# A change to a kernel

A Trainium2 kernel in raw Bass. Each change is traced through the code before it is run; then its result is given, and at the end why.

## The inputs

The reference program's inputs, by name, type and shape:

~~~text
L0_attn_z: float32 [4, 1024, 128]
L0_attn_ln_scale: float32 [128]
L0_attn_ln_bias: float32 [128]
L0_attn_w_qkv: float32 [128, 384]
L0_attn_w_proj: float32 [128, 128]
L0_attn_b_proj: float32 [128]
L0_ffn_W_r: float32 [128, 128]
L0_ffn_W_k: float32 [128, 128]
L0_ffn_W_v: float32 [128, 128]
L0_ffn_mu_r: float32 [128]
L0_ffn_mu_k: float32 [128]
L1_attn_W_attn: float32 [128, 384]
L1_attn_W_proj: float32 [128, 128]
L1_ffn_Wg: float32 [8, 128]
L1_ffn_W1: float32 [8, 128, 512]
L1_ffn_b1: float32 [8, 512]
L1_ffn_W2: float32 [8, 512, 128]
L1_ffn_b2: float32 [8, 128]
~~~

## The kernel

This version passes the check below. Parts that the changes do not touch are left out, as marked.

~~~python
import concourse.bass as bass
from concourse import mybir
from contextlib import ExitStack
F32 = mybir.dt.float32
BF16 = mybir.dt.bfloat16
I32 = mybir.dt.int32
ALU = mybir.AluOpType
ACT = mybir.ActivationFunctionType
AX = mybir.AxisListType
P = 128
B, T, D, H, HD = 4, 1024, 128, 16, 8
NT = B * T // P
TB = T // P
EPS = 1e-5
ATT_SCALE = float(HD) ** -0.5
NPART = 3
ROWS = NPART * NPART * HD
KROWS = 96
HQ = 4
QUADS = B * H // HQ
LM = 64
PAIRS = H // 2
NPAIR = B * PAIRS
# ... lines 24 to 29 stand in the diff
class Link:
    def __init__(self, eng, sem, turn=None, per=0, start=0):
        self.eng, self.sem, self.turn, self.per, self.n = eng, sem, turn, per, start
    def __call__(self, ins):
        self.n += 1
        ins.then_inc(self.sem, 1)
        self.eng.wait_ge(self.sem, self.n if self.turn is None else self.turn * self.per + self.n)
    def end(self):
        assert self.n == self.per, self.n
def at(turn, per, k):
    return turn * per + k
def over_last(ap, n):
    return ap.unsqueeze(2).broadcast_to([ap.shape[0], ap.shape[1], n])
class Program:
    pass
def make(nc, ctx, ins):
    g = Program()
    g.nc = nc
    (g.x_in, g.ln_scale, g.ln_bias, g.w_qkv, g.w_proj, g.b_proj, g.W_r, g.W_k, g.W_v, g.mu_r, g.mu_k,
     g.W_attn, g.W_proj, g.Wg, g.W1, g.b1, g.W2, g.b2, g.out) = ins
    g.sb = lambda name, shape, dt=F32: ctx.enter_context(nc.sbuf_tensor(name, shape, dt))
# ... lines 51 to 64 stand in the diff
    g.wproj0 = g.sb("wproj0", [P, P])
    g.wrT = g.sb("wrT", [P, P])
    g.wkT = g.sb("wkT", [P, P])
# ... lines 68 to 70 left out
    g.wgT = g.sb("wgT", [P, E])
    g.b1T = g.sb("b1T", [P, E * HC])
# ... lines 73 to 75 left out
    g.mask4 = g.sb("mask4", [P, 4])
    g.headmask = g.sb("headmask", [P, H])
    g.q_ops = g.dram("q_ops", [QUADS, HQ, ROWS + NPART, T], BF16)
# ... lines 79 to 86 stand in the diff
def setup(g, ctx):
    nc, sem = g.nc, g.sem
    with ExitStack() as mem:
        raw = mem.enter_context(nc.sbuf_tensor("w_raw", [P, 3 * D], F32))
        wrkv = mem.enter_context(nc.sbuf_tensor("wrkv_raw", [P, 3, D], F32))
        wg = mem.enter_context(nc.sbuf_tensor("wg_raw", [E, D], F32))
        b1raw = mem.enter_context(nc.sbuf_tensor("b1_raw", [E * HC, P], F32))
        zeros = mem.enter_context(nc.sbuf_tensor("zeros", [P, NPART * T // 2], F32))
    with nc.Block() as block:
        @block.sync
        def _(sp):
            xin = g.x_in.rearrange("b (n p) d -> p (b n) d", p=P)
            for b in range(B):
                sp.dma_start(g.X[:, b * TB:(b + 1) * TB, :], xin[:, b * TB:(b + 1) * TB, :])\
                  .then_inc(sem("setup_moved"), 16)
            for i, w in enumerate((g.W_r, g.W_k, g.W_v)):
                sp.dma_start(wrkv[:, i, :], w[:, :]).then_inc(sem("w_loaded"), 16)
            sp.dma_start(wg[:, :], g.Wg[:, :]).then_inc(sem("w_loaded"), 16)
            sp.dma_start(b1raw[:, :], g.b1.rearrange("e (c p) -> (e c) p", p=P)).then_inc(sem("w_loaded"), 16)
            sp.dma_start(raw[:, :], g.w_qkv[:, :]).then_inc(sem("w_loaded"), 16)
            sp.dma_start(g.wproj0[:, :], g.w_proj[:, :]).then_inc(sem("setup_moved"), 16)
            sp.dma_start(g.wqkv1[:, :], g.W_attn[:, :]).then_inc(sem("setup_moved"), 16)
            sp.dma_start(g.wproj1[:, :], g.W_proj[:, :]).then_inc(sem("setup_moved"), 16)
            sp.dma_start(g.bproj[:, :], g.b_proj.rearrange("(a n) -> a n", a=1).broadcast_to([P, D]))\
              .then_inc(sem("setup_moved"), 16)
            for i, v in enumerate((g.ln_scale, g.ln_bias, g.mu_r, g.mu_k)):
                sp.dma_start(g.cols[:, i:i + 1], v.rearrange("(p a) -> p a", a=1))\
                  .then_inc(sem("w_loaded"), 16)
            sp.wait_ge(sem("zeros_set"), 1)
            sp.dma_start(g.q_ops.rearrange("q h r t -> (q h) r t")[:, ROWS:ROWS + NPART, :],
                         zeros[0:QUADS * HQ, 0:NPART * T // 2].bitcast(BF16).rearrange("p (r t) -> p r t", r=NPART))\
              .then_inc(sem("setup_moved"), 16)
            sp.wait_ge(sem("setup_moved"), 16 * (B + 4 + 1))
        @block.gpsimd
        def _(pool):
            link = Link(pool, sem("pool_step"))
            link(nc.gpsimd.memset(g.ident[:, :], 0.0))
            nc.gpsimd.affine_select(out=g.ident[:, :], in_=g.ident[:, :], compare_op=ALU.not_equal, fill=1.0,
                                    base=0, pattern=[[-1, P]], channel_multiplier=1).then_inc(sem("ident_set"), 1)
            link(nc.gpsimd.memset(g.headmask[:, :], float(LM) / T))
            link(nc.gpsimd.affine_select(out=g.headmask[:, :], in_=g.headmask[:, :], compare_op=ALU.is_ge,
                                         fill=0.0, base=0, pattern=[[-HD, H]], channel_multiplier=1))
            link(nc.gpsimd.affine_select(out=g.headmask[:, :], in_=g.headmask[:, :], compare_op=ALU.is_ge,
                                         fill=0.0, base=HD - 1, pattern=[[HD, H]], channel_multiplier=-1))
            nc.gpsimd.memset(zeros[:, :], 0.0).then_inc(sem("zeros_set"), 1)
            pool.wait_ge(sem("zeros_set"), 1)
            nc.gpsimd.memset(g.eps_pow[:, :], -0.5)
            g.pool_steps = link.n
        @block.vector
        def _(dve):
            dve.wait_ge(sem("zeros_set"), 1)
            link = Link(dve, sem("dve_step"))
            link(nc.vector.reduce_sum(g.mask4[:, :], g.headmask[:, :].rearrange("p (j i) -> p i j", i=4), AX.X))
            nc.vector.tensor_scalar(g.mask4[:, :], g.mask4[:, :], float(T) / LM, None, ALU.mult)
            dve.wait_ge(sem("w_loaded"), 16 * 10)
            for c in range(3):
                nc.vector.tensor_copy(g.wqkv0[:, c, :], raw[:, :].rearrange("p (n c) -> p n c", c=3)[:, :, c])
            nc.vector.tensor_scalar(g.cols[:, 4:6], g.cols[:, 2:4], -1.0, 1.0, ALU.mult, ALU.add)
            dve.wait_ge(sem("wT_ready"), 1)
            for i, dst in enumerate((g.wrT, g.wkT, g.wvT)):
                nc.vector.tensor_copy(dst[:, :], g.ps[:, i * P:(i + 1) * P])
            nc.vector.tensor_copy(g.wgT[:, :], g.ps[:, 3 * P:3 * P + E])
            nc.vector.tensor_copy(g.b1T[:, :], g.bank(1)[:, 0:E * HC])
            g.dve_steps = link.n
        @block.tensor
        def _(pe):
            pe.wait_ge(sem("ident_set"), 1)
            pe.wait_ge(sem("w_loaded"), 16 * 10)
            for i in range(3):
                nc.tensor.transpose(g.ps[:, i * P:(i + 1) * P], wrkv[:, i, :], g.ident[:, :])
            nc.tensor.transpose(g.ps[:, 3 * P:3 * P + E], wg[:, :], g.ident[0:E, 0:E])
            nc.tensor.transpose(g.bank(1)[:, 0:E * HC], b1raw[:, :], g.ident[0:E * HC, 0:E * HC])\
              .then_inc(sem("wT_ready"), 1)
# ... lines 160 to 162 left out
        last = nc.tensor.matmul(dst[:, t * n:(t + 1) * n], lhs[:, t * P:(t + 1) * P], rhs, start=True, stop=True)
# ... lines 164 to 166 left out
        last = nc.tensor.matmul(dst[:, j * BANK:(j + 1) * BANK], lhs, rhs[:, j * BANK:(j + 1) * BANK],
                                start=True, stop=True)
# ... lines 169 to 178 left out
def layer0_inputs(g):
    nc, sem = g.nc, g.sem
    with ExitStack() as mem:
        sb = lambda name, shape, dt=F32: mem.enter_context(nc.sbuf_tensor(name, shape, dt))
# ... lines 183 to 200 left out
        sg = sb("a_sg", [P, T])
# ... lines 202 to 210 left out
    with nc.Block() as block:
        @block.vector
        def _(dve):
            def norm(n, part, before=True):
                link = Link(dve, sem("a_norm"), n, NORM_LINKS, (0, 3, 5, 7)[part])
# ... lines 216 to 220 left out
                elif part == 1:
                    link(nc.vector.tensor_tensor(sq[:, :, :], xc[:, :, :], xc[:, :, :], ALU.mult))
                    link(nc.vector.reduce_sum(ss8, sq[:, :, :], AX.X))
                    nc.vector.tensor_scalar(v8, ss8, 1.0 / D, EPS, ALU.mult, ALU.add).then_inc(sem("a_var"), 1)
                elif part == 2:
# ... lines 226 to 233 left out
                    nc.vector.tensor_scalar(v28, t8, 1.0 / D, EPS, ALU.mult, ALU.add).then_inc(sem("a_var"), 1)
# ... lines 235 to 239 left out
            def batch(b, before, more):
                link = Link(dve, sem("a_dve"), b, 2)
                dve.wait_ge(sem("a_xnT"), at(b, 1, 1))
                for j, dst in enumerate((xrT, xkT)):
                    link(nc.vector.tensor_scalar(tmp[:, :], xnT[:, 0:T], g.cols[:, 4 + j:5 + j], None, ALU.mult))
                    nc.vector.scalar_tensor_tensor(dst[:, :], xnT[:, 1:T + 1], g.cols[:, 2 + j:3 + j], tmp[:, :],
                                                   ALU.mult, ALU.add).then_inc(sem("a_shifted"), 1)
# ... lines 247 to 283 left out
        def _(pool):
            nc.gpsimd.memset(vs[:, :, :, HD:2 * HD], 1.0).then_inc(sem("a_const"), 1)
            with pool.Fori(0, B) as b:
                pool.wait_ge(sem("a_var"), at(b, 2, 1))
                nc.gpsimd.tensor_tensor(rstd8, v8, g.eps_pow[:, :], ALU.pow).then_inc(sem("a_rstd"), 1)
                pool.wait_ge(sem("a_var"), at(b, 2, 2))
                nc.gpsimd.tensor_tensor(r28, v28, g.eps_pow[:, :], ALU.pow).then_inc(sem("a_rstd"), 1)
                pool.wait_ge(sem("a_xn"), at(b, 1, 1))
                nc.gpsimd.tensor_tensor(g.XN[:, bass.ds(b * TB, TB), :], xnb[:, :, :],
                                        g.bproj[:, :].unsqueeze(1).broadcast_to([P, TB, D]), ALU.add)\
                  .then_inc(sem("a_xn_kept"), 1)
        @block.scalar
        def _(act):
            def batch(b, before, more):
                act.wait_ge(sem("a_T_ps"), at(b, 2, 1))
                act.activation(xnT[:, 1:T + 1], D0, ACT.Copy).then_inc(sem("a_xnT"), 1)
# ... lines 300 to 302 left out
                for j, src in enumerate((D2, D3)):
# ... lines 304 to 306 left out
                    act.activation(part[j][0][:, :], src, ACT.Copy).then_inc(sem("a_part1"), 1)
                if before:
                    act.wait_ge(sem("a_stored1"), b * (16 * 2 * NPART))
                for j in range(2):
                    act.wait_ge(sem("a_res"), at(b, 2, j + 1))
                    act.activation(part[j][1][:, :], res[j][:, :], ACT.Copy).then_inc(sem("a_part2"), 1)
# ... lines 313 to 317 left out
                act.activation(vs[:, :, :, 0:HD].rearrange("p h n d -> p n h d"),
                               D0.rearrange("p (n h d) -> p n h d", h=H, d=HD), ACT.Copy).then_inc(sem("a_vs"), 1)
                act.wait_ge(sem("a_r"), at(b, 1, 1))
                act.activation(rg[:, :], D1, ACT.Sigmoid).then_inc(sem("a_sigr"), 1)
                act.wait_ge(sem("a_prod"), at(b, 1, 1))
                act.activation(sg[:, :], pr[:, :], ACT.Sigmoid).then_inc(sem("a_sigp"), 1)
            all_batches(act, batch)
        @block.tensor
        def _(pe):
# ... lines 327 to 354 left out
        def _(sp):
            def batch(b, before, more):
                for i in range(NPART):
                    sp.wait_ge(sem(f"a_part{i + 1}"), at(b, 2, 2))
                    for j, ops in enumerate((g.q_ops, g.k_ops)):
                        for m in range(NPART):
                            r = NPART * i + m if j == 0 else NPART * m + i
                            dst = ops[bass.ds(b * (H // HQ), H // HQ), :, r * HD:(r + 1) * HD, :]
                            sp.dma_start(dst.rearrange("q h d t -> (q h) d t"), part[j][i][:, :])\
                              .then_inc(sem(f"a_stored{i}"), 16)
                sp.wait_ge(sem("a_vs"), at(b, 1, 1))
                sp.wait_ge(sem("a_const"), 2)
                sp.dma_start(g.v_ops[bass.ds(b * (H // HQ), H // HQ), :, :, :].rearrange("q p h n -> p q h n"),
                             vs[:, :, :, :].rearrange("p (q h) n c -> p q h (n c)", q=H // HQ))\
                  .then_inc(sem("a_v_stored"), 16)
            all_batches(sp, batch)
            for i in range(NPART):
                sp.wait_ge(sem(f"a_stored{i}"), 16 * 2 * NPART * B)
            sp.wait_ge(sem("a_v_stored"), 16 * B)
SLOTS = 3
UNITS = 32
GROUPS = UNITS // 2
MAXES = 64
ITEMS = MAXES + 1
LATE = 4
# ... lines 380 to 385 stand in the diff
        sb = lambda name, shape, dt=F32: mem.enter_context(nc.sbuf_tensor(name, shape, dt))
        q = [sb(f"b_q{c}", [KROWS, HQ, T], BF16) for c in range(SLOTS)]
        k = [sb(f"b_k{c}", [KROWS, HQ, T], BF16) for c in range(SLOTS)]
        v = [sb(f"b_v{c}", [P, HQ * P + 2 * HD]) for c in range(SLOTS)]
        ex = sb("b_exp_ring", [P, E_RING, 2, BANK])
        acc = sb("b_acc", [P, 2, BANK])
        mx = sb("b_mx", [P, MAXES])
        m = sb("b_m", [P, HQ * TB])
# ... lines 394 to 400 stand in the diff
    last_quad = lambda j, c: isinstance(j, int) and j * SLOTS + c == QUADS - 1
    beyond = lambda j, c: isinstance(j, int) and j * SLOTS + c >= QUADS
    through = lambda u: ITEMS + (u + 1 + LEAD) * ITEMS // UNITS
# ... lines 404 to 414 left out
    with nc.Block() as block:
        @block.vector
        def _(dve):
# ... lines 418 to 421 left out
            nc.vector.memset(credit[:, 4:5], 0.0).then_inc(sem("b_exp_done"), 2)
            def item(j, n, c, block):
# ... lines 424 to 426 left out
                if block is not None:
                    if (n % ITEMS, block) == (LATE + 1, LATE) and isinstance(j, int) and j * SLOTS + c == 0:
                        nc.vector.memset(credit[:, 5:6], 0.0).then_inc(sem("b_max_done"), 1)
# ... lines 430 to 441 left out
                link = Link(dve, sem("b_dve"), j, 3 * SLOTS, 3 * c)
# ... lines 443 to 457 left out
        def _(act):
            def evacuate(j, half):
# ... lines 460 to 462 left out
                act.activation(acc[:, s, :], AV, ACT.Copy).then_inc(sem("b_acc"), 1)
            def quad(j, c, carry, flush):
                for u in range(UNITS):
# ... lines 466 to 469 left out
                    act.activation(ex[:, n % E_RING, :, :], g.bank(b, 2).rearrange("p (h t) -> p h t", h=2),
                                   ACT.Exp, scale=ATT_SCALE).then_inc(sem("b_exp_done"), 1)
# ... lines 472 to 483 left out
        def _(pe):
# ... lines 485 to 512 left out
            def quad(j, c, carry, flush):
                s = c % SLOTS
                for u in range(UNITS):
                    n = UNITS * c + u
                    half, kb, pair = u // 16, u // 2 % TB, u % 2
# ... lines 518 to 539 left out
            with pe.Fori(0, LOOPED) as j:
# ... lines 541 to 544 left out
        @block.gpsimd
        def _(pool):
            nc.gpsimd.memset(credit[:, 0:1], 0.0).then_inc(sem("b_av"), 3)
            nc.gpsimd.memset(credit[:, 1:2], 0.0).then_inc(sem("b_acc"), 1)
# ... lines 549 to 554 stand in the diff
                one = bass.ds(quad, 1)
                sp.dma_start(q[c][0:ROWS + NPART, :, :], g.q_ops[one, :, :, :].rearrange("a h r t -> (a r) h t"))\
                  .then_inc(sem(f"b_loaded{c}"), 16)
                sp.dma_start(k[c][0:ROWS, :, :], g.k_ops[one, :, :, :].rearrange("a h r t -> (a r) h t"))\
# ... lines 559 to 561 left out
            def store_maxima(j, c):
                n = ITEMS * (c + 1) + (1 if last_quad(j, c) else LATE + 1)
                sp.wait_ge(sem("b_max_done"), j * (SLOTS * ITEMS) + n)
                for i in range(NPART):
                    dst = q[c % SLOTS][ROWS + i:ROWS + i + 1, :, :].rearrange("r h (t x) -> r (h t) x", x=P)
                    sp.dma_start(dst, neg[:, i, :]).then_inc(sem("b_m_loaded"), 16)
            def store_half(j, c, half):
                sp.wait_ge(sem("b_acc"), val(j, 2, c, half + 1 + 1))
                for h in range(HQ):
                    dst = g.av_out[bass.ds(j * SLOTS + c, 1), h, :, half * BANK:(half + 1) * BANK]
                    sp.dma_start(dst.rearrange("a r t -> (a r) t"), acc[32 * h:32 * h + 2 * HD, half, :])\
# ... lines 573 to 583 left out
                load(c, c)
                if c == 0:
                    sp.wait_ge(sem("b_loaded0"), 16 * 3)
# ... lines 587 to 595 stand in the diff
            for c in range(SLOTS + 1):
# ... lines 597 to 603 stand in the diff
    nc, sem = g.nc, g.sem
    g.LG = g.sb("logits", [P, NT, E])
    g.KS = g.sb("k_softmax", [P, NPAIR, LM])
# ... lines 607 to 609 left out
    g.CW = g.sb("choice_weight", [P, TOPK, NT])
    g.gates = g.sb("r_gates", [P, NT, E])
    g.gx = g.sb("r_gx", [P, NT, E])
    g.oh = g.sb("r_onehot", [P, TOPK, NT, E])
    g.rsum = g.sb("r_sum", [P, NT])
    g.fold = g.sb("r_fold", [P, TOPK * NT, 6])
    g.idx = g.sb("r_idx", [P, TOPK, NT])
    g.upper = g.sb("r_upper", [P, P])
    g.ones = g.sb("r_ones", [P, P])
    g.iint = g.sb("r_iota_int", [P, E + TOPK * NT], I32)
    g.iof = g.sb("r_iota", [P, E + TOPK * NT])
    with ExitStack() as mem:
        sb = lambda name, shape, dt=F32: mem.enter_context(nc.sbuf_tensor(name, shape, dt))
# ... lines 623 to 646 left out
        credit = sb("c_credit", [P, 2])
# ... lines 648 to 654 left out
    with nc.Block() as block:
        @block.vector
        def _(dve):
            def router(part):
                link = Link(dve, sem("dve_step"), start=g.dve_steps)
# ... lines 660 to 689 left out
            def norm(n, part):
                mine = bass.ds(n * TB, TB)
                link = Link(dve, sem("c_norm"), n, NORM_LINKS, (0, 0, 1, 4, 5, 6)[part])
                if part == 0:
                    dve.wait_ge(sem("c_s"), at(n, 1, 1))
                    nc.vector.tensor_tensor(t1[:, :, :], tiles(D0), g.XN[:, mine, :], ALU.add).then_inc(sem("c_t1"), 1)
                    dve.wait_ge(sem("c_t1"), at(n, 1, 1))
                if part == 1:
# ... lines 698 to 700 left out
                    nc.vector.tensor_tensor(xb[:, :, :], g.X[:, mine, :], t1[:, :, :], ALU.add).then_inc(sem("c_x"), 1)
# ... lines 702 to 708 left out
                if part == 4:
                    link(nc.vector.reduce_sum(ss8, t1[:, :, :], AX.X))
                    nc.vector.tensor_scalar(v8, ss8, 1.0 / D, EPS, ALU.mult, ALU.add).then_inc(sem("c_var"), 1)
# ... lines 712 to 718 left out
            def batch(b, more):
                link = Link(dve, sem("c_dve"), b, 6)
# ... lines 721 to 729 left out
                nc.vector.tensor_scalar(kl[:, :], ksums, float(LM) / T, None, ALU.mult).then_inc(sem("c_landmarks"), 1)
                dve.wait_ge(sem("c_K_ps"), at(b, 1, 1))
                link(nc.vector.reduce_max(kmx, KPS, AX.X))
                nc.vector.tensor_tensor(kx[:, :, :], KPS, over_last(kmx, LM), ALU.subtract).then_inc(sem("c_kx"), 1)
                for p in range(PAIRS):
                    dve.wait_ge(sem("c_n_ps"), at(b, PAIRS, p + 1))
                    nc.vector.reduce_max(nm[:, p:p + 1], (D1, D2)[p % 2], AX.X, negate=True).then_inc(sem("c_nm"), 1)
                    if p == 0:
# ... lines 738 to 740 left out
                        nc.vector.tensor_tensor(g.KS[:, bass.ds(b * PAIRS, PAIRS), :], ke[:, :, :],
                                                over_last(krec, LM), ALU.mult).then_inc(sem("c_K"), 1)
                        dve.wait_ge(sem("c_zeroed"), 2)
                        for i in range(2):
                            half = slice(LM * i, LM * i + LM)
                            nc.vector.tensor_tensor(g.KB[half, bass.ds(b * PAIRS, PAIRS), half], ke[half, :, :],
                                                    over_last(krec[half, :], LM), ALU.mult).then_inc(sem("c_K"), 1)
# ... lines 748 to 757 left out
                for r in range(2):
                    for i in range(2):
                        half = slice(LM * i, LM * i + LM)
                        src = g.bank(1)[half, r * P:(r + 1) * P].rearrange("p (j c) -> p j c", j=4)
                        c = (2 * r + i) * HD
                        dst = g.NV[half, bass.ds(b * PAIRS, PAIRS), :].rearrange("p (j r) d -> p j r d", r=2)
# ... lines 764 to 779 left out
        def _(pool):
            nc.gpsimd.memset(credit[:, 0:1], 0.0).then_inc(sem("c_q_kept"), 16)
            nc.gpsimd.memset(credit[:, 1:2], 0.0).then_inc(sem("c_nv_kept"), 4)
            def rstd(n):
                pool.wait_ge(sem("c_var"), at(n, 1, 1))
                nc.gpsimd.tensor_tensor(rstd8, v8, g.eps_pow[:, :], ALU.pow).then_inc(sem("c_rstd"), 1)
            rstd(0)
            nc.gpsimd.memset(g.KB[:, :, :], 0.0).then_inc(sem("c_zeroed"), 1)
            nc.gpsimd.memset(g.NV[:, NPAIR:, :], 0.0).then_inc(sem("c_zeroed"), 1)
            link = Link(pool, sem("pool_step"), start=g.pool_steps)
            link(nc.gpsimd.memset(g.upper[:, :], 1.0))
            link(nc.gpsimd.affine_select(out=g.upper[:, :], in_=g.upper[:, :], compare_op=ALU.is_gt, fill=0.0,
                                         base=0, pattern=[[1, P]], channel_multiplier=-1))
            nc.gpsimd.memset(g.ones[:, :], 1.0)
            nc.gpsimd.iota(g.iint[:, 0:E], pattern=[[1, E]], base=-E, channel_multiplier=0)
            link(nc.gpsimd.iota(g.iint[:, E:], pattern=[[P, TOPK * NT]], base=E * CAP, channel_multiplier=1))
            nc.gpsimd.tensor_copy(g.iof[:, :], g.iint[:, :]).then_inc(sem("r_iota"), 1)
            with pool.Fori(1, B) as n:
                rstd(n)
            g.pool_steps = link.n
        @block.scalar
        def _(act):
            def keep_x(n):
                act.wait_ge(sem("c_x"), at(n, 1, 1))
                act.activation(g.X[:, bass.ds(n * TB, TB), :], xb[:, :, :], ACT.Copy).then_inc(sem("c_x_kept"), 1)
            def keep_xn(n):
                act.wait_ge(sem("c_xn"), at(n, 1, 1))
                act.activation(g.XN[:, bass.ds(n * TB, TB), :], xnb[:, :, :], ACT.Copy).then_inc(sem("c_xn_kept"), 1)
            def batch(b, more):
                act.wait_ge(sem("c_xT_ps"), at(b, 1, 1))
                act.activation(xT[:, :], D0, ACT.Copy).then_inc(sem("c_xT"), 1)
                act.wait_ge(sem("c_q_ps"), at(b, 1, 1))
                act.wait_ge(sem("c_q_kept"), at(b, 16, 16))
                act.activation(qT[:, :], D1, ACT.Copy).then_inc(sem("c_qT"), 1)
                act.wait_ge(sem("c_k_ps"), at(b, 1, 1))
                act.activation(kT[:, :], D2, ACT.Copy).then_inc(sem("c_kT"), 1)
                act.wait_ge(sem("c_v_ps"), at(b, 1, 1))
                act.activation(v1[:, :, :], tiles(D3), ACT.Copy).then_inc(sem("c_v"), 1)
# ... lines 818 to 822 left out
                def transposed_out(p):
                    act.wait_ge(sem("c_enT_ps"), at(b, PAIRS, p + 1))
                    act.activation(enT[:, :, p * P:(p + 1) * P], tiles(D3), ACT.Copy).then_inc(sem("c_enT"), 1)
# ... lines 826 to 847 left out
        def _(pe):
# ... lines 849 to 911 left out
        def _(sp):
            def load(b):
# ... lines 914 to 916 left out
                src = g.recs[bass.ds(b, 1), :, :].rearrange("a h t -> (a h) t").unsqueeze(1).broadcast_to([H, HD, T])
                sp.dma_start(den[:, :], src).then_inc(sem("c_av"), 16)
# ... lines 919 to 923 left out
            for i, (lo, hi) in enumerate(parts):
                for b in range(lo, hi):
                    src = g.av_out[b * 4:b * 4 + 4, :, HD, :].rearrange("q h (c t) -> (q h) c t", t=P)
                    sp.dma_start(dens[:, b, :], src).then_inc(sem(f"c_dens{i}"), 16)
# ... lines 928 to 944 left out
def inverse_and_routing(g):
    nc, sem = g.nc, g.sem
    g.WM = g.sb("w_landmark", [P, NPAIR, 32])
    g.ROW = g.sb("row_taken", [P, TOPK * NT], I32)
    g.rows_out = g.sb("row_sent", [P, TOPK * NT], I32)
    kb = g.KB
    with ExitStack() as mem:
        sb = lambda name, shape, dt=F32: mem.enter_context(nc.sbuf_tensor(name, shape, dt))
        A = sb("i_a", [P, NPAIR, P])
        X = sb("i_x", [P, NPAIR, P])
# ... lines 955 to 968 left out
    with nc.Block() as block:
        @block.gpsimd
        def _(pool):
            link = Link(pool, sem("pool_step"), start=g.pool_steps)
# ... lines 973 to 976 left out
            while s < TOPK * NT:
                link(nc.gpsimd.tensor_tensor(tot[:, c, s:, :], tot[:, a, s:, :], tot[:, a, :TOPK * NT - s, :], ALU.add))
# ... lines 979 to 981 left out
            link(nc.gpsimd.tensor_tensor(tot[:, c, :, :], tot[:, 3, :, :], tot[:, a, :, :], ALU.add))
# ... lines 983 to 985 left out
            flat = lambda ap: ap.rearrange("p k n -> p (k n)")
            fold(link, nc, g.fold, cnt, tot[:, c, :, :], ALU.add)
            link(nc.gpsimd.tensor_scalar(within, cnt, float(CAP), None, ALU.is_lt))
            link(nc.gpsimd.tensor_tensor(flat(g.CW[:, :, :]), flat(g.CW[:, :, :]), within, ALU.mult))
            link(nc.gpsimd.tensor_scalar(start, flat(g.idx[:, :, :]), float(E), float(CAP), ALU.add, ALU.mult))
            link(nc.gpsimd.tensor_tensor(w1, start, cnt, ALU.add))
            link(nc.gpsimd.tensor_tensor(w1, w1, g.iof[:, E:], ALU.subtract))
            link(nc.gpsimd.tensor_tensor(w1, w1, within, ALU.mult))
            link(nc.gpsimd.tensor_tensor(w1, w1, g.iof[:, E:], ALU.add))
            link(nc.gpsimd.tensor_copy(g.rows_out[:, :], w1))
            link(nc.gpsimd.tensor_scalar(w2, cnt, float(CAP - 1), None, ALU.min))
# ... lines 997 to 1006 stand in the diff
            nc.vector.memset(twin[:, :], 0.0).then_inc(sem("i_twin"), 1)
            dve.wait_ge(sem("i_twin"), 1)
            for half in halves:
# ... lines 1010 to 1015 left out
            link = Link(dve, sem("dve_step"), start=g.dve_steps)
            dve.wait_ge(sem("i_colsum"), 1)
            link(nc.vector.reduce_max(den[:, :], g.bank(0, 4).rearrange("p (n c) -> p n c", c=LM), AX.X))
            nc.vector.reciprocal(den[:, :], den[:, :]).then_inc(sem("i_den"), 1)
            dve.wait_ge(sem("i_den"), 1)
            nc.vector.tensor_tensor(AQ[:, :, LM:P], eye2[:, :].unsqueeze(1).broadcast_to([P, NPAIR, LM]),
                                    over_last(den[:, :], LM), ALU.mult).then_inc(sem("i_den"), 1)
            for n in range(NG):
                dve.wait_ge(sem("i_gram"), n + 1)
                nc.vector.tensor_tensor(grp(A, n), bankg(n), over_last(den[:, n * GR:(n + 1) * GR], P), ALU.mult)\
# ... lines 1026 to 1043 left out
        def _(act):
# ... lines 1045 to 1057 left out
            with act.Fori(0, ITERS) as it:
                for n in range(NG):
                    act.wait_ge(sem("i_mm"), at(it, MM0, 2 * NG + n + 1))
                    act.activation(grp(AQ, n), bankg(n), ACT.Copy, scale=0.25).then_inc(sem("i_act"), 1)
# ... lines 1062 to 1070 left out
            act.activation(z[:, 0:NPAIR, :], firsts, ACT.Copy).then_inc(sem("i_z_out"), 1)
# ... lines 1072 to 1075 left out
            for r in range(2):
                for i, half in enumerate(halves):
                    c = 16 * r + HD * i
                    act.activation(wm[half, :, r, c:c + HD], w[half, :, r, :], ACT.Copy).then_inc(sem("i_wm"), 1)
        @block.tensor
        def _(pe):
# ... lines 1082 to 1131 left out
def layer1_attention(g):
    nc, sem = g.nc, g.sem
    QS = 4
    with ExitStack() as mem:
        sb = lambda name, shape, dt=F32: mem.enter_context(nc.sbuf_tensor(name, shape, dt))
# ... lines 1137 to 1157 left out
    with nc.Block() as block:
        @block.sync
        def _(sp):
            def load(b, t):
                if not (isinstance(b, int) and b == 0 and t < QS):
                    sp.wait_ge(sem("f_scores"), cnt(b, t - QS))
                sp.dma_start(qs[:, t % QS, :], g.q1_keep[bass.ds(b, 1), :, t * P:(t + 1) * P]
                             .rearrange("a p t -> (a p) t")).then_inc(sem(f"f_q{t % QS}"), 16)
            turns(sp, lambda b, t, own, before: load(b, t), 0)
        @block.vector
        def _(dve):
# ... lines 1169 to 1177 left out
            def step(b, t, own, before):
                if own:
                    s = t % 2
                    ps = g.bank(2 * s, 2).rearrange("p (h n) -> p h n", n=LM)
                    dve.wait_ge(sem("f_scores"), cnt(b, t))
                    nc.vector.reduce_max(mh[:, s, :], ps, AX.X).then_inc(sem("f_max"), 1)
# ... lines 1184 to 1198 left out
        def _(act):
# ... lines 1200 to 1226 left out
            for t in range(AFTER_P):
                if t < AFTER_T:
                    step(B, t, False, TB)
                else:
                    n = t - AFTER_P
                    act.wait_ge(sem("f_s"), cnt(B, n))
                    act.activation(g.G[:, B * TB + n, :], OUT, ACT.Copy).then_inc(sem("f_out"), 1)
        @block.tensor
        def _(pe):
            pe.wait_ge(sem("f_klm"), B)
            pe.wait_ge(sem("f_sums"), 5)
            def step(b, t, own, before):
# ... lines 1239 to 1246 left out
                if before >= AFTER_T and (own or t < AFTER_T):
# ... lines 1248 to 1251 left out
                    for p in range(PAIRS):
                        last = nc.tensor.transpose(g.ps[:, 4 * BANK + p * P:4 * BANK + (p + 1) * P],
# ... lines 1254 to 1256 left out
                if before >= AFTER_Y and (own or t < AFTER_Y):
# ... lines 1258 to 1260 left out
                    if before >= AFTER_Y + 1:
                        pe.wait_ge(sem("f_yT"), cnt(b, n - 1))
                    for dst, by in ((NUM, lambda p: wm[:, n % QS, p, :]), (DEN, lambda p: sums[:, p % 2, :])):
                        for r in range(2):
                            for j in range(4):
                                last = nc.tensor.matmul(dst[32 * j:32 * j + 32, :], by(2 * j + r),
                                                        lT[:, n % 2, 2 * j + r, :], start=(r == 0), stop=(r == 1))
                    last.then_inc(sem("f_y"), 1)
                if before >= AFTER_P:
                    n = t - AFTER_P
                    pe.wait_ge(sem("f_yT"), cnt(b, n))
                    if before >= AFTER_P + 1:
                        pe.wait_ge(sem("f_out"), cnt(b, n - 1))
# ... lines 1274 to 1287 stand in the diff
        b2 = [sb(f"e_b2{c}", [P, D]) for c in range(2)]
        xT = sb("e_xT", [P, CAP])
# ... lines 1290 to 1295 stand in the diff
    rows = lambda t: P if t < XT - 1 else LASTROWS
    with nc.Block() as block:
        @block.sync
        def _(sp):
            def load(j, c):
                one = bass.ds(j * 2 + c, 1)
                flat = lambda ap: ap.rearrange("a p n -> (a p) n")
                first = (j * 2 + c) * CAP
                s = f"e_loaded{c}"
                sp.dma_start(xe[c][:, 0:XT - 1, :],
                             g.x_disp[bass.ds(first, (XT - 1) * P), :].rearrange("(t p) d -> p t d", p=P))\
                  .then_inc(sem(s), 16)
                sp.dma_start(xe[c][0:LASTROWS, XT - 1, :], g.x_disp[bass.ds(first + (XT - 1) * P, LASTROWS), :])\
                  .then_inc(sem(s), 16)
                sp.dma_start(w1[c][:, :], flat(g.W1[one, :, :])).then_inc(sem(s), 16)
# ... lines 1311 to 1338 stand in the diff
                    for i in range(3):
                        n = 4 if i < 2 else 1
                        r = P if i < 2 else LASTROWS
                        w = n * P if i < 2 else LASTROWS
# ... lines 1343 to 1349 stand in the diff
                        dve.wait_ge(sem("e_y_ps"), ex(j, 3, c, i + 1))
                        nc.vector.tensor_tensor(y[c][0:r, 4 * i:4 * i + n, :],
                                                g.ps[0:r, (6 + i % 2) * BANK:(6 + i % 2) * BANK + n * P]
                                                .rearrange("p (n c) -> p n c", c=P),
                                                b2[c][0:r, :].unsqueeze(1).broadcast_to([r, n, D]), ALU.add)\
                          .then_inc(sem("e_y"), 1)
        @block.scalar
        def _(act):
            with act.Fori(0, E // 2) as j:
                for c in range(2):
                    act.wait_ge(sem("e_b1"), ex(j, 1, c, 1))
                    for i in range(HC):
                        for m, (lo, hi) in enumerate(CHUNKS):
                            n = i * NCH + m
                            act.wait_ge(sem("e_h_ps"), ex(j, HC * NCH, c, n + 1))
                            act.activation(hT[c][:, i, lo:hi], g.ps[:, (3 + n % 3) * BANK:(3 + n % 3) * BANK + hi - lo],
                                           ACT.Gelu, bias=b1[c][:, i:i + 1]).then_inc(sem("e_h"), 1)
        @block.tensor
        def _(pe):
            with pe.Fori(0, E // 2) as j:
# ... lines 1370 to 1376 stand in the diff
                    pe.wait_ge(sem("e_xT"), ex(j, 3, c, 3))
                    for i in range(HC):
                        for m, (lo, hi) in enumerate(CHUNKS):
                            n = i * NCH + m
                            if n >= 3:
                                pe.wait_ge(sem("e_h"), ex(j, HC * NCH, c, n - 2))
                            nc.tensor.matmul(g.ps[:, (3 + n % 3) * BANK:(3 + n % 3) * BANK + hi - lo],
                                             w1[c][:, i * P:(i + 1) * P], xT[:, lo:hi], start=True, stop=True)\
                              .then_inc(sem("e_h_ps"), 1)
                    pe.wait_ge(sem("e_h"), ex(j, HC * NCH, c, HC * NCH))
                    for t in range(XT):
                        r = rows(t)
                        if t == 2 * 4:
                            pe.wait_ge(sem("e_y"), ex(j, 3, c, 1))
                        col = (6 + t // 4 % 2) * BANK + t % 4 * P
                        for i in range(HC):
                            last = nc.tensor.matmul(g.ps[0:r, col:col + D], hT[c][:, i, t * P:t * P + r], w2[c][:, i, :],
                                                    start=(i == 0), stop=(i == HC - 1))
                        if t % 4 == 3 or t == XT - 1:
                            last.then_inc(sem("e_y_ps"), 1)
                    pe.wait_ge(sem("e_y"), ex(j, 3, c, 3))
def combine(g):
    nc, sem = g.nc, g.sem
    with ExitStack() as mem:
        sb = lambda name, shape, dt=F32: mem.enter_context(nc.sbuf_tensor(name, shape, dt))
# ... lines 1402 to 1444 stand in the diff
                sp.dma_start(dst[:, s, :], g.X[:, s, :]).then_inc(sem("out_stored"), 16)
            sp.wait_ge(sem("out_stored"), 16 * B)
def two_layers(nc, *ins):
    with ExitStack() as ctx:
        g = make(nc, ctx, ins)
        setup(g, ctx)
        layer0_inputs(g)
        layer0_attention(g)
        layer0_outputs(g)
        inverse_and_routing(g)
        layer1_attention(g)
        experts(g)
        combine(g)
_INS = ['L0_attn_z', 'L0_attn_ln_scale', 'L0_attn_ln_bias', 'L0_attn_w_qkv', 'L0_attn_w_proj', 'L0_attn_b_proj',
# ... lines 1459 to 1461 left out
def kernel(**inputs):
# ... lines 1463 to 1468 left out
    for name in _INS:
        a = _np.ascontiguousarray(inputs[name])
        arrays[f"in_{name}_dram"] = a
        args.append(nc.dram_tensor(f"in_{name}_dram", a.shape, _mybir.dt.from_np(a.dtype), kind="ExternalInput").ap())
    for i, (shape, dtype) in enumerate(_OUTS):
        dt = _mybir.dt.from_np(_np.dtype(dtype))
        args.append(nc.dram_tensor(f"out_{i}_dram", shape, dt, kind="ExternalOutput").ap())
# ... lines 1476 to 1479 left out
~~~

## The check

Each version is built for the chip and then run in the instruction-level simulator with its race detector on. The run must end, and the outputs must be finite and agree with the reference within bounds. A version can fail by a data race, a semaphore race, a deadlock, NaN or inf, wrong values, a read of memory that it has not written, or a refusal by the build. The simulator fills memory that was never written with NaN and refuses most reads of bytes that still belong to an earlier tile.

## Change 1, to the kernel above

~~~diff
--- before.py
+++ after.py
@@ -24,6 +24,8 @@
 E, TOPK = 8, 2
 CAP = int(round(TOPK * B * T * 1.05 / E))
 ENTRIES = TOPK * B * T
+XT = -(-CAP // P)
+LASTROWS = CAP - (XT - 1) * P
 HID = 512
 HC = HID // P
 BANK = 512
@@ -51,14 +53,17 @@
     sems = {}
     def sem(name):
         if name not in sems:
-            sems[name] = ctx.enter_context(nc.semaphore(name))
+            sems[name] = nc.alloc_semaphore(name=name)
         return sems[name]
-    g.sem = sem
+    def retire(prefix):
+        nc.clear_and_free_semaphores([sems.pop(name) for name in list(sems) if name.startswith(prefix)])
+    g.sem, g.retire = sem, retire
     g.dram = lambda name, shape, dt=F32: nc.dram_tensor(name, shape, dt, kind="Internal").ap()
     g.ps = ctx.enter_context(nc.psum_tensor("psum", [P, 8 * BANK], F32))
     g.bank = lambda k, n=1: g.ps[:, k * BANK:(k + n) * BANK]
     g.X = g.sb("x_res", [P, NT, D])
-    g.XN = g.sb("x_norm", [P, NT, D])
+    g.XNW = g.sb("x_norm", [P, NT, D + 1])
+    g.XN = g.XNW[:, :, 0:D]
     g.G = g.sb("gate_or_attn", [P, NT, D])
     g.ident = g.sb("ident", [P, P])
     g.wqkv0 = g.sb("wqkv0", [P, 3, P])
@@ -79,8 +84,8 @@
     g.k_ops = g.dram("k_ops", [QUADS, HQ, ROWS, T], BF16)
     g.v_ops = g.dram("v_ops", [QUADS, P, HQ, TB * 2 * HD])
     g.av_out = g.dram("av_out", [QUADS, HQ, 2 * HD, T])
-    g.x_disp = g.dram("x_disp", [E * CAP + ENTRIES, D])
-    g.y_exp = g.dram("y_exp", [E * CAP, D])
+    g.x_disp = g.dram("x_disp", [E * CAP + ENTRIES, D + 1])
+    g.y_tok = g.dram("y_tok", [ENTRIES + 2 * XT * P, D])
     g.recs = g.dram("recs", [B, H, T])
     g.q1_keep = g.dram("q1_keep", [B, P, T])
     return g
@@ -380,6 +385,7 @@
 LEAD = 8
 MAX_BANKS = 3
 E_RING = 6
+DISP_ROW = CAP * (D + 1) // 5
 def layer0_attention(g):
     nc, sem = g.nc, g.sem
     with ExitStack() as mem:
@@ -394,7 +400,7 @@
         credit = sb("b_credit", [P, 6])
         neg_rest = sb("b_neg_rest", [HQ * TB, P])
         neg = sb("b_neg", [HQ * TB, NPART, P], BF16)
-        zeros = sb("b_zeros", [E * 5, 2048])
+        zeros = sb("b_zeros", [P, 2048])
     AV = g.bank(3)
     LOOPED = QUADS // SLOTS - 1
     val = lambda j, per, c, n: j * (SLOTS * per) + (c * per + n)
@@ -549,6 +555,7 @@
             for s in range(2):
                 nc.gpsimd.memset(credit[:, 2 + s:3 + s], 0.0).then_inc(sem(f"b_stored{s}"), 16 * HQ)
             nc.gpsimd.memset(zeros[:, :], 0.0).then_inc(sem("b_zeros"), 1)
+            g.retire("a_")
         @block.sync
         def _(sp):
             def load(quad, c):
@@ -587,9 +594,12 @@
             store_maxima(0, 0)
             sp.wait_ge(sem("b_zeros"), 1)
             flat = g.x_disp[0:E * CAP, :].rearrange("(q r) d -> q (r d)", q=E * 5)
-            for i in range(0, CAP * D // 5, 2048):
-                n = min(2048, CAP * D // 5 - i)
-                sp.dma_start(flat[:, i:i + n], zeros[:, 0:n]).then_inc(sem("disp_zeroed"), 16)
+            for i in range(0, DISP_ROW, 2048):
+                n = min(2048, DISP_ROW - i)
+                sp.dma_start(flat[:, i:i + n], zeros[0:E * 5, 0:n]).then_inc(sem("disp_zeroed"), 16)
+            flat = g.y_tok[0:ENTRIES, :].rearrange("(q r) d -> q (r d)", q=P)
+            for i in range(0, ENTRIES * D // P, 2048):
+                sp.dma_start(flat[:, i:i + 2048], zeros[:, :]).then_inc(sem("disp_zeroed"), 16)
             with sp.Fori(0, LOOPED) as j:
                 for c in range(SLOTS):
                     quad(j, c)
@@ -597,7 +607,7 @@
                 quad(LOOPED, c)
             for s in range(2):
                 sp.wait_ge(sem(f"b_stored{s}"), 16 * HQ * (QUADS + 1))
-            sp.wait_ge(sem("disp_zeroed"), 16 * -(-(CAP * D // 5) // 2048))
+            sp.wait_ge(sem("disp_zeroed"), 16 * (-(-DISP_ROW // 2048) + ENTRIES * D // P // 2048))
 def heads_of(ap, mask, n):
     return ap.unsqueeze(1).broadcast_to([P, H, n]), over_last(mask, n)
 def layer0_outputs(g):
@@ -997,10 +1007,14 @@
             link(nc.gpsimd.tensor_tensor(w2, w2, start, ALU.add))
             link(nc.gpsimd.tensor_copy(g.ROW[:, :], w2))
             for k in range(TOPK):
+                if k:
+                    pool.wait_ge(sem("dispatched"), 16 * k * NT)
+                link(nc.gpsimd.tensor_scalar(g.XNW[:, :, D:D + 1], g.iof[:, E + k * NT:E + (k + 1) * NT].unsqueeze(2),
+                                             float(1 - E * CAP), None, ALU.add))
                 for t in range(NT):
                     n = k * NT + t
                     pool.indirect_dma_start(g.x_disp[:, :], bass.IndirectOffsetOnAxis(g.rows_out[:, n:n + 1], 0),
-                                            g.XN[:, t, :], None).then_inc(sem("dispatched"), 16)
+                                            g.XNW[:, t, :], None).then_inc(sem("dispatched"), 16)
             pool.wait_ge(sem("dispatched"), 16 * TOPK * NT)
         @block.vector
         def _(dve):
@@ -1274,14 +1288,12 @@
                     nc.tensor.matmul(OUT, yT[:, n % 2, :], g.wproj1[:, :], start=True, stop=True)\
                       .then_inc(sem("f_s"), 1)
             turns(pe, step, AFTER_P)
-XT = -(-CAP // P)
-LASTROWS = CAP - (XT - 1) * P
 CHUNKS = [(i * CAP // 3, (i + 1) * CAP // 3) for i in range(3)]
 def experts(g):
     nc, sem = g.nc, g.sem
     with ExitStack() as mem:
         sb = lambda name, shape, dt=F32: mem.enter_context(nc.sbuf_tensor(name, shape, dt))
-        xe = [sb(f"e_x{c}", [P, XT, D]) for c in range(2)]
+        xe = [sb(f"e_x{c}", [P, XT, D + 1]) for c in range(2)]
         w1 = [sb(f"e_w1{c}", [P, HID]) for c in range(2)]
         w2 = [sb(f"e_w2{c}", [P, HC, D]) for c in range(2)]
         b1 = [sb(f"e_b1{c}", [P, HC]) for c in range(2)]
@@ -1290,6 +1302,10 @@
         hT = [sb(f"e_hT{c}", [P, HC, CAP]) for c in range(2)]
         y = [sb(f"e_y{c}", [P, XT, D]) for c in range(2)]
         credit = sb("e_credit", [P, 2])
+        unused = sb("e_unused", [P, 2, XT])
+        free = sb("e_free", [P, 2, XT])
+        dest = [sb(f"e_dest{c}", [P, XT], I32) for c in range(2)]
+    SENT = 16 * XT
     NCH = len(CHUNKS)
     LOADS = 16 * 5
     ex = lambda j, per, c, n: j * (2 * per) + (c * per + n)
@@ -1311,28 +1327,35 @@
                 sp.dma_start(w2[c][:, :, :], g.W2[one, :, :].rearrange("a (c p) d -> (a p) c d", p=P))\
                   .then_inc(sem(s), 16)
                 sp.dma_start(b2[c][:, :], g.b2[one, :].broadcast_to([P, D])).then_inc(sem(s), 16)
-            def store(j, c):
-                sp.wait_ge(sem("e_y"), ex(j, 3, c, 3))
-                first = (j * 2 + c) * CAP
-                sp.dma_start(g.y_exp[bass.ds(first, (XT - 1) * P), :].rearrange("(t p) d -> p t d", p=P),
-                             y[c][:, 0:XT - 1, :]).then_inc(sem(f"e_stored{c}"), 16)
-                sp.dma_start(g.y_exp[bass.ds(first + (XT - 1) * P, LASTROWS), :], y[c][0:LASTROWS, XT - 1, :])\
-                  .then_inc(sem(f"e_stored{c}"), 16)
             for c in range(2):
+                sp.wait_ge(sem("e_set"), c + 1)
                 load(0, c)
             with sp.Fori(0, E // 2 - 1) as j:
                 for c in range(2):
-                    store(j, c)
+                    sp.wait_ge(sem("e_y"), ex(j, 3, c, 3))
                     load(j + 1, c)
-            for c in range(2):
-                store(E // 2 - 1, c)
-                sp.wait_ge(sem(f"e_stored{c}"), 32 * (E // 2 + 1))
         @block.gpsimd
         def _(pool):
             for c in range(2):
-                nc.gpsimd.memset(credit[:, c:c + 1], 0.0).then_inc(sem(f"e_stored{c}"), 32)
+                nc.gpsimd.memset(xe[c][:, XT - 1, :], 0.0).then_inc(sem("e_set"), 1)
+            for c in range(2):
+                nc.gpsimd.memset(credit[:, c:c + 1], 0.0).then_inc(sem(f"e_sent{c}"), SENT)
+            nc.gpsimd.tensor_scalar(unused[:, :, :], g.iof[:, E:E + 2 * XT].rearrange("p (c t) -> p c t", c=2),
+                                    float(ENTRIES + 1 - E * CAP), None, ALU.add).then_inc(sem("e_unused"), 1)
+            for j in range(E // 2):
+                for c in range(2):
+                    pool.wait_ge(sem("e_dest"), ex(j, 1, c, 1))
+                    for t in range(XT):
+                        if t % 4 == 0:
+                            pool.wait_ge(sem("e_y"), ex(j, 3, c, t // 4 + 1))
+                        r = rows(t)
+                        pool.indirect_dma_start(g.y_tok[:, :], bass.IndirectOffsetOnAxis(dest[c][0:r, t:t + 1], 0),
+                                                y[c][0:r, t, :], None).then_inc(sem(f"e_sent{c}"), 16)
+            for c in range(2):
+                pool.wait_ge(sem(f"e_sent{c}"), SENT * (E // 2 + 1))
         @block.vector
         def _(dve):
+            dve.wait_ge(sem("e_unused"), 1)
             with dve.Fori(0, E // 2) as j:
                 for c in range(2):
                     nc.vector.tensor_copy(b1[c][:, :], g.b1T[:, bass.ds((j * 2 + c) * HC, HC)]).then_inc(sem("e_b1"), 1)
@@ -1343,7 +1366,14 @@
                         dve.wait_ge(sem("e_xT_ps"), ex(j, 3, c, i + 1))
                         nc.vector.tensor_copy(xT[:, i * BANK:i * BANK + w], g.ps[:, i * BANK:i * BANK + w])\
                           .then_inc(sem("e_xT"), 1)
-                    dve.wait_ge(sem(f"e_stored{c}"), j * 32 + 32)
+                    dve.wait_ge(sem(f"e_sent{c}"), j * SENT + SENT)
+                    dve.wait_ge(sem(f"e_loaded{c}"), j * LOADS + LOADS)
+                    sent = xe[c][:, :, D]
+                    nc.vector.scalar_tensor_tensor(free[:, c, :], sent, 0.0, unused[:, c, :], ALU.is_equal, ALU.mult)\
+                      .then_inc(sem("e_free"), 1)
+                    dve.wait_ge(sem("e_free"), ex(j, 1, c, 1))
+                    nc.vector.scalar_tensor_tensor(dest[c][:, :], sent, -1.0, free[:, c, :], ALU.add, ALU.add)\
+                      .then_inc(sem("e_dest"), 1)
                     for i in range(3):
                         n = 4 if i < 2 else 1
                         r = P if i < 2 else LASTROWS
@@ -1370,7 +1400,7 @@
                 for c in range(2):
                     pe.wait_ge(sem(f"e_loaded{c}"), j * LOADS + LOADS)
                     for t in range(XT):
-                        last = nc.tensor.transpose(g.ps[:, t * P:t * P + rows(t)], xe[c][0:rows(t), t, :],
+                        last = nc.tensor.transpose(g.ps[:, t * P:t * P + rows(t)], xe[c][0:rows(t), t, 0:D],
                                                    g.ident[0:rows(t), 0:rows(t)])
                         if t % 4 == 3 or t == XT - 1:
                             last.then_inc(sem("e_xT_ps"), 1)
@@ -1402,43 +1432,53 @@
         yk = sb("g_y", [P, TOPK, NT, D])
         f = sb("g_f", [P, NT, D])
         sg = sb("g_sg", [P, NT, D])
+        fg = sb("g_fg", [P, NT, D])
     with nc.Block() as block:
         @block.gpsimd
         def _(pool):
-            for t in range(NT):
-                for k in range(TOPK):
-                    n = k * NT + t
-                    pool.indirect_dma_start(yk[:, k, t, :], None, g.y_exp[:, :],
-                                            bass.IndirectOffsetOnAxis(g.ROW[:, n:n + 1], 0))\
-                        .then_inc(sem(f"g_gathered{t // TB}"), 16)
+            for b in range(B):
+                s = slice(b * TB, (b + 1) * TB)
+                pool.wait_ge(sem("g_f"), (b + 1) * TB)
+                nc.gpsimd.tensor_tensor(fg[:, s, :], f[:, s, :], g.G[:, s, :], ALU.mult).then_inc(sem("g_fg"), 1)
         @block.vector
         def _(dve):
-            link = Link(dve, sem("dve_step"), start=g.dve_steps)
             def finish(b):
                 s = slice(b * TB, (b + 1) * TB)
                 dve.wait_ge(sem("g_sg"), b + 1)
-                link(nc.vector.tensor_tensor(f[:, s, :], f[:, s, :], sg[:, s, :], ALU.mult))
-                link(nc.vector.tensor_tensor(f[:, s, :], f[:, s, :], g.G[:, s, :], ALU.mult))
-                nc.vector.tensor_tensor(g.X[:, s, :], g.X[:, s, :], f[:, s, :], ALU.add).then_inc(sem("g_x"), 1)
+                dve.wait_ge(sem("g_fg"), b + 1)
+                nc.vector.tensor_tensor(fg[:, s, :], fg[:, s, :], sg[:, s, :], ALU.mult).then_inc(sem("g_step"), 1)
+                dve.wait_ge(sem("g_step"), b + 1)
+                nc.vector.tensor_tensor(g.X[:, s, :], g.X[:, s, :], fg[:, s, :], ALU.add).then_inc(sem("g_x"), 1)
             for b in range(B):
-                s = slice(b * TB, (b + 1) * TB)
-                dve.wait_ge(sem(f"g_gathered{b}"), 16 * TOPK * TB)
-                for k in range(TOPK):
-                    link(nc.vector.tensor_tensor(yk[:, k, s, :], yk[:, k, s, :], over_last(g.CW[:, k, s], D), ALU.mult))
-                nc.vector.tensor_tensor(f[:, s, :], yk[:, 0, s, :], yk[:, 1, s, :], ALU.add).then_inc(sem("g_f"), 1)
-                dve.wait_ge(sem("g_f"), b + 1)
+                for t in range(b * TB, (b + 1) * TB):
+                    dve.wait_ge(sem("g_first"), t + 1)
+                    nc.vector.scalar_tensor_tensor(f[:, t, :], yk[:, 1, t, :], g.CW[:, 1, t:t + 1], yk[:, 0, t, :],
+                                                   ALU.mult, ALU.add).then_inc(sem("g_f"), 1)
                 if b >= 1:
                     finish(b - 1)
             finish(B - 1)
         @block.scalar
         def _(act):
+            def gate(b):
+                s = slice(b * TB, (b + 1) * TB)
+                act.wait_ge(sem("g_f"), (b + 1) * TB)
+                act.activation(sg[:, s, :], f[:, s, :], ACT.Sigmoid).then_inc(sem("g_sg"), 1)
+            for b in range(B):
+                act.wait_ge(sem(f"g_loaded{b}"), 16 * TOPK)
+                for t in range(b * TB, (b + 1) * TB):
+                    act.activation(yk[:, 0, t, :], yk[:, 0, t, :], ACT.Copy, scale=g.CW[:, 0, t:t + 1])\
+                       .then_inc(sem("g_first"), 1)
+                if b >= 1:
+                    gate(b - 1)
+            gate(B - 1)
+        @block.sync
+        def _(sp):
+            src = g.y_tok[0:ENTRIES, :].rearrange("(k n p) d -> p k n d", p=P, k=TOPK)
+            dst = g.out.rearrange("b (n p) d -> p (b n) d", p=P)
             for b in range(B):
                 s = slice(b * TB, (b + 1) * TB)
-                act.wait_ge(sem("g_f"), b + 1)
-                act.activation(sg[:, s, :], f[:, s, :], ACT.Sigmoid).then_inc(sem("g_sg"), 1)
-        @block.sync
-        def _(sp):
-            dst = g.out.rearrange("b (n p) d -> p (b n) d", p=P)
+                for k in range(TOPK):
+                    sp.dma_start(yk[:, k, s, :], src[:, k, s, :]).then_inc(sem(f"g_loaded{b}"), 16)
             for b in range(B):
                 s = slice(b * TB, (b + 1) * TB)
                 sp.wait_ge(sem("g_x"), b + 1)
~~~

### Trace

1. Hunks in order.
- Constants: XT and LASTROWS move up, with CAP = round(1075.2) = 1075, XT = 9, LASTROWS = 51, ENTRIES = 8192.
- `make`: semaphores come from `alloc_semaphore`; `retire` is added; `g.XN` becomes a view of `g.XNW` [P, 32, 129].
- DRAM: x_disp gets 129 columns; y_tok [8192 + 2304, 128] replaces y_exp.
- Attention: DISP_ROW; zeros grows to 128 partitions; `g.retire("a_")`; y_tok is zeroed; new disp_zeroed total.
- Routing: column D of XNW carries the entry number.
- Experts: xe is wider; unused, free and dest are added; stores become Pool scatters counted on e_sent.
- Combine: direct loads of y_tok, ACT scaling, a Pool product into fg, new semaphores.

2. Zeroing. DISP_ROW = 1075·129//5 = 27735, and the 40 views of x_disp hold 8·1075·129/40 = 27735 each. Starts 0, 2048, …, 26624 make 14 DMAs, the last 1111 wide. y_tok rows 0..8191 give [128, 8192], hence 4 DMAs. The final wait is 16·(14 + 4) = 288, and 18 DMAs add exactly that. The zeros memset precedes them through `sp.wait_ge(sem("b_zeros"), 1)`.

3. `g.retire("a_")`. Can an a_ wait still be pending? It runs in the Block after layer0_inputs, whose SP waits for all a_stored and a_v_stored totals; no later printed line names an a_ semaphore. The new question is reuse of the freed numbers. The vector, scalar and tensor bodies are written before the Pool body, so their names already exist. b_stored and b_zeros are named before the retire. In the SP body, `disp_zeroed` is a first naming in the printed lines. Its increments follow b_zeros, which the Pool raises before the clear, so nothing printed orders clear before increment. If the allocator hands back a just-freed number to `disp_zeroed`, clear and increment are unordered on one semaphore. Which number it hands out is not printed, and the Trainium skill does not say. This stays an open risk, not a finding.

4. XNW. Earlier uses such as `g.XN[:, bass.ds(b * TB, TB), :]` index a three-dimensional view, and each keeps its shape; left-out uses cannot be checked. Column 128 is first written by the routing `tensor_scalar` under `link`, before the scatter reads it. iof is E·CAP + p + 128·i, so adding 1 − 8600 gives entry + 1. For k = 0, t = 0, p = 0 the mark is 1; for k = 1, t = 31, p = 127 it is 8192.

5. Is the column rewritten under a DMA still reading it? At k = 1, `pool.wait_ge(sem("dispatched"), 16 * k * NT)` waits 512, the full count of the 32 scatters of k = 0. No further scatter is in flight to fill the count. Overflow entries go to rows from E·CAP up, inside x_disp.

6. Experts, first loads. Pool clears all 128 partitions of `xe[c][:, XT - 1, :]`; SP waits `e_set` at c + 1, with both increments from the in-order Pool queue. The loads then write 8 whole tiles and 51 rows of the ninth. Partitions 51..127 stay zero for good, so `sent` is defined everywhere. LOADS = 80 equals five DMAs.

7. Destinations. unused = 8193 + p + 128·(9c + t). A zero mark gives dest = 0 − 1 + unused, from 8192 to 8192 + 2303 = 10495, within 10496 rows. A mark m gives m − 1. The values are below 2^24, hence exact. Both inputs are SBUF tensors starting at partition 0, so the quadrant hazard does not arise; the second operation waits on e_free at 2j + c + 1. The int32 output of the DVE operation has no contrary printed rule.

8. Scatter counts. SENT = 144. At j = 0, DVE waits 144, given by the credit memset. At j = 1 it waits 288, credit plus nine scatters of j = 0. At j = 3 it waits 576, and the end waits 720 = 144·5. Can a later scatter fill the count? The scatter of (j, c) waits on e_dest of (j, c), which DVE issues only after the e_sent wait for j − 1. The count is therefore whole. It also orders reuse of y, dest and the spare rows, which repeat across j.

9. y readiness. Pool waits e_y at 6j + 3c + 1, +2 and +3 before t = 0, 4 and 8. DVE writes tiles 0..3, 4..7, then 8 with 51 rows. The scatter takes r = 51 there, matching.

10. Is xe reloaded too early? `sp.wait_ge(sem("e_y"), ex(j, 3, c, 3))` stands where store had it. DVE's two reads of sent are ahead of the e_y writes in its strict FIFO. PE's transposes and both matmul stages feed e_y. For a cycle: DVE at (1, 0) needs scatters (0, 0), which need only e_y and e_dest of (0, 0), already passed. There is none.

11. Combine loads. y_tok writes are complete because Pool waits 720 on both e_sent; the next Block follows. Rows k·4096 + t·128 + p match `"(k n p) d -> p k n d"`. Dropped entries read the zeros of step 2, and CW is zero there through `within`. Each g_loaded{b} has its own 32.

12. Combine arithmetic. ACT scales yk[:, 0, t] after g_loaded; DVE reads yk1 behind g_first t + 1, which comes after both loads. g_f totals 8, 16, 24, 32; Pool and ACT wait 8(b + 1). ACT runs gate(0) after the scaling of b = 1, DVE runs finish(0) after f of b = 1, and gate(0) needs g_f 8, already given. finish(3) follows gate(3), which needs 32. No cycle appears.

13. fg is written by Pool on slice b, then DVE after g_fg b + 1, then read after g_step b + 1. SP stores X after g_x. The ACT scale operand is a [P, 1] SBUF slice, a pointer form the Trainium skill's ScalarE page allows. Pool touches no PSUM here. fg adds 16 KiB, beside combine tiles of 64 KiB.

14. Weighing. Every new count, index range and ordering closes. The one exposed place is the retire of step 3: clear against first use of `disp_zeroed`, real only if the number is reused at once. The riskiest new data access, the scatter into y_tok reused across j, is closed by `dve.wait_ge(sem(f"e_sent{c}"), j * SENT + SENT)`. The forecast is a pass, with a semaphore race as the chief alternative.

Verdict before the run: it passes the check (chance of passing: 62 in 100).

### Result

The version failed with a semaphore race.

~~~text
SemaphoreRace: SP (I-6119) increments semaphore 107:disp_zeroed from 0 to 16 but is not ordered after Pool (I-6098), which cleared it: on hardware the increment may land before that and be discarded.
~~~

## Trying a fix

Step 3 named this fault: `disp_zeroed`, first named in the SP body after `g.retire("a_")`, got freed number 107, so SP's increment (I-6119) is unordered against Pool's clear (I-6098). A repair must allocate `disp_zeroed` before the retire; naming it just there keeps the retire.

~~~diff
--- before.py
+++ after.py
@@ -556,4 +556,5 @@
                 nc.gpsimd.memset(credit[:, 2 + s:3 + s], 0.0).then_inc(sem(f"b_stored{s}"), 16 * HQ)
             nc.gpsimd.memset(zeros[:, :], 0.0).then_inc(sem("b_zeros"), 1)
+            sem("disp_zeroed")
             g.retire("a_")
         @block.sync
~~~

The name now takes a number while all the a_ numbers are still held, so the clear cannot touch it. The message's DMA follows the SP loads on `b_loaded0`, which drew no complaint. Remaining risks are another name first met in left-out SP lines, names of the next Block that reuse freed numbers, and a fault in the experts or combine stage that this stop hid. The counts traced there close, so a pass is likely. Chance of passing: 86 in 100.

The patched version stopped with an error in the simulator.

~~~text
RuntimeError: Attempt to update semaphore #209 e_sent0 in software dma but it must start at 0 and instead its value is 144
~~~

### A second try, on top of the first

The semaphore race is gone; the run now reaches the experts, where a second fault that it hid shows. `nc.gpsimd.memset(credit[:, c:c + 1], 0.0).then_inc(sem(f"e_sent{c}"), SENT)` raises semaphore 209, `e_sent0`, by SENT = 16·9 = 144 before any scatter. The first Pool `indirect_dma_start` is a software DMA and finds 144 where 0 is required. The Trainium skill's DMA page asks the same: a DMA semaphore must be 0 at first DMA use. The old stores took a like credit, but SP issued them; change 1 moved the increments to Pool. `e_sent1` has the same slip. A repair must drop the credit and subtract it from both waits: DVE waits j·144, the end 144·4 = 576. `dispatched` carries no credit.

~~~diff
--- before.py
+++ after.py
@@ -1303,5 +1303,4 @@
         hT = [sb(f"e_hT{c}", [P, HC, CAP]) for c in range(2)]
         y = [sb(f"e_y{c}", [P, XT, D]) for c in range(2)]
-        credit = sb("e_credit", [P, 2])
         unused = sb("e_unused", [P, 2, XT])
         free = sb("e_free", [P, 2, XT])
@@ -1340,6 +1339,4 @@
             for c in range(2):
                 nc.gpsimd.memset(xe[c][:, XT - 1, :], 0.0).then_inc(sem("e_set"), 1)
-            for c in range(2):
-                nc.gpsimd.memset(credit[:, c:c + 1], 0.0).then_inc(sem(f"e_sent{c}"), SENT)
             nc.gpsimd.tensor_scalar(unused[:, :, :], g.iof[:, E:E + 2 * XT].rearrange("p (c t) -> p c t", c=2),
                                     float(ENTRIES + 1 - E * CAP), None, ALU.add).then_inc(sem("e_unused"), 1)
@@ -1354,5 +1351,5 @@
                                                 y[c][0:r, t, :], None).then_inc(sem(f"e_sent{c}"), 16)
             for c in range(2):
-                pool.wait_ge(sem(f"e_sent{c}"), SENT * (E // 2 + 1))
+                pool.wait_ge(sem(f"e_sent{c}"), SENT * (E // 2))
         @block.vector
         def _(dve):
@@ -1368,5 +1365,5 @@
                         nc.vector.tensor_copy(xT[:, i * BANK:i * BANK + w], g.ps[:, i * BANK:i * BANK + w])\
                           .then_inc(sem("e_xT"), 1)
-                    dve.wait_ge(sem(f"e_sent{c}"), j * SENT + SENT)
+                    dve.wait_ge(sem(f"e_sent{c}"), j * SENT)
                     dve.wait_ge(sem(f"e_loaded{c}"), j * LOADS + LOADS)
                     sent = xe[c][:, :, D]
~~~

Both `e_sent` semaphores now start at 0 and only scatters raise them. At j = 0 DVE waits for 0 and goes on; at j it waits for the 9j scatters before, 16 each. Scatters of turn j still follow `e_dest`, so none fills an earlier count. New is a wait for 0 in a register loop, which should be accepted. The combine stage has not yet been shown to run and may hide a third fault. Chance of passing: 80 in 100.

The patched version passed the check.

The run confirms the two patches together, on no chip: `disp_zeroed` keeps a number outside the cleared set, and DVE accepts a wait for 0 at j = 0. Both faults are cured with no order added; only the credit is given up, and the retire and the scatters stay. The run of the first patch had already got past the race. Both tries say what "a repair must" do, and that is too strict. A wait that orders SP's increments after the clear would also mend the race, and a credit kept on a semaphore of its own, or a first turn without the wait, would also leave `e_sent` at 0 for the first scatter. Reuse of freed numbers in later Blocks rests on the order between Blocks, which the check accepted.

## Why change 1 failed

The first rule comes from the message: an increment that is meant to count after the clear of its semaphore must be ordered after that clear, or on hardware it may be discarded. SP finally waits for 16·(14 + 4) = 288, exactly what 18 DMAs give, so a lost increment would leave SP waiting for ever. That is harm on a chip; not run. Before the change, `ctx.enter_context(nc.semaphore(name))` held each number to the end, so none was reused.

The second rule is that a semaphore raised by a software DMA must stand at 0 when the first such DMA uses it. It comes from the second message. The stores of the kernel before the change carried a credit too, on `e_stored`, but SP issued them, and that version passed the check.

The trace in hindsight. Step 3 found the exact pair and the missing order: the increments "follow b_zeros, which the Pool raises before the clear". It then left this as "an open risk, not a finding" because the allocator's choice was unseen. Step 14 called it "real only if the number is reused at once" and forecast a pass.

The untested assumption was that the freed numbers would stay unused. The printed code spoke against it. The call is named `clear_and_free_semaphores`, it runs before the SP body is written, and the next new name goes to `nc.alloc_semaphore`. Giving numbers back has little purpose except reuse. An ordering line or a number taken before the retire would have given safety, and the printed lines had neither.

Step 8 hid the second fault. It took "the credit memset" as sound and added it into 144, 288, 576 and 720. The sums are right, but it did not ask whether a semaphore of Pool DMAs may start above 0. Step 14 is therefore false where it calls the retire "the one exposed place": the credit was a second one. The change had moved the credit from stores that SP issued to scatters that Pool issues. The patched version needs 0 to 432 in the loop and 576 at the end.

To carry over. When a change clears and frees semaphores inside a Block whose other engine bodies are still to be written, treat every name first used afterwards as a possible holder of a freed number, and look for an order that puts its increments after the clear. When a change moves DMAs to Pool, check also that nothing raises their semaphore before the first of them.
